# A change to a kernel

A Trainium2 kernel in raw Bass. Each change is traced through the code before it is run; then its result is given, and at the end why.

## The inputs

From the reference program:

~~~python
kernel_name = 'mk_conv_preact_d2_conv_nchw512_r4_0d3fc5'
~~~

The reference program's inputs, by name, type and shape:

~~~text
x: float32 [16, 128, 16, 16]
L0_conv_g_norm: float32 [128]
L0_conv_q_w1: float32 [128, 128]
L0_conv_q_dw: float32 [128, 1, 3, 3]
L0_conv_k_w1: float32 [128, 128]
L0_conv_k_dw: float32 [128, 1, 3, 3]
L0_conv_v_w1: float32 [128, 128]
L0_conv_v_dw: float32 [128, 1, 3, 3]
L0_conv_out_w: float32 [128, 128]
L0_conv_g_out: float32 [128]
L1_conv_w_qkv: float32 [384, 128]
L1_conv_w_dw: float32 [384, 1, 5, 5]
L1_conv_w_pw: float32 [384, 8, 1, 1]
L1_conv_w_proj: float32 [128, 256]
L1_conv_bn_gamma: float32 [128]
L1_conv_bn_beta: float32 [128]
L1_conv_bn_mean: float32 [128]
L1_conv_bn_var: float32 [128]
~~~

## The kernel

This version passes the check below. Parts that the changes do not touch are left out, as marked.

~~~python
from contextlib import ExitStack
import concourse.bass as bass
from concourse import mybir
F32 = mybir.dt.float32
F32R = mybir.dt.float32r
I32 = mybir.dt.int32
ALU = mybir.AluOpType
ACT = mybir.ActivationFunctionType
AX = mybir.AxisListType
P = 128
C = 128
B, HH, WW = 16, 16, 16
NPOS = HH * WW
PAIRS = B // 2
PC = 2 * NPOS
XL, XH = 4, 4
CG = 8
NG = 3 * C // CG
GT = C // CG
HD0 = 16
HD1 = 8
NH1 = C // HD1
# ... lines 23 to 25 left out
PAD = 16
FRONT1 = 11
CONV_BANKS = 2, 0
EARLY = 2
GN1 = ((0, 2, 8), (2, 5, 11), (5, 8, 14))
TSLOTS = 4
EPS = 1e-5
ATT_EPS = 1e-15
RSQRT_MAGIC = 1597463007.0
NEWTON = 3
def conv_blocks_kernel(nc, x, g_norm, q_w1, q_dw, k_w1, k_dw, v_w1, v_dw, out_w, g_out,
                       w_qkv, w_dw, w_pw, w_proj, bn_gamma, bn_beta, bn_mean, bn_var, out):
    ctx = ExitStack()
    with ctx:
        def sb(name, shape, dt=F32):
            return ctx.enter_context(nc.sbuf_tensor(name, shape, dt))
        def sem(name):
            return ctx.enter_context(nc.semaphore(name))
# ... lines 44 to 47 left out
        cpos = sb("cpos", [P, 3, PAIRS, XL, C])
        tband = sb("tband", [P, TSLOTS, K1 * C])
        taps1 = sb("taps1", [P, NG * K1 * PITCH1])
        ring_v = sb("ring_v", [P, 2, 2, XL, C + 1])
# ... lines 52 to 66 left out
        mask_b = sb("mask_b", [P, 2])
# ... lines 68 to 94 left out
        with nc.sbuf_tensor("rings", [P, 5, 2, PC], F32) as rings:
            ring_a, ring_b, ring_c, ring_d, ring_e = (rings[:, n] for n in range(5))
        band_parts = sb("band_parts", [P, TSLOTS, 2, K1 * C], F32R)
        with nc.sbuf_tensor("taps0", [P, NG * K0 * PITCH0], F32) as taps0:
            pass
        cin_parts = sb("cin_parts", [P, TSLOTS, 2, B * HH], F32R)
        bank = [ctx.enter_context(nc.psum_tensor(f"bank{n}", [P, 512], F32)) for n in range(8)]
# ... lines 102 to 132 left out
        s_tb = sem("band_ready")
        s_hi = sem("high_parts_ready")
        s_lo = sem("low_parts_ready")
        s_grp = sem("conv_groups_done")
        s_ce = sem("conv_banks_free")
        s_qs = sem("a_q_shifted")
        s_qe = sem("a_q_exp")
        s_qn = sem("a_q_normed")
        s_kq = sem("a_kq_transposed")
        s_kn = sem("a_k_max_ready")
        s_ke = sem("a_k_exp_ready")
        s_qc = sem("a_q_channel_major")
        s_kt = sem("a_k_back_transposed")
        s_kp = sem("a_k_pos_major")
        s_vm = sem("a_v_masked")
        s_cx = sem("a_ctx_done")
        s_cm = sem("a_ctx_masked")
        s_o = sem("a_attn_done")
        s_th = sem("a_tanh_ready")
        s_sl = sem("a_silu_ready")
        s_pr = sem("a_proj_done")
        s_zt = sem("a_z_transposed")
        s_x1 = sem("x1_ready")
        s_xg1 = sem("b_xg_ready")
        s_q1 = sem("b_q_ready")
        s_k1 = sem("b_k_ready")
        s_v1 = sem("b_v_ready")
        s_kv = sem("b_kv_done")
        s_kvm = sem("b_kv_masked")
        s_qt1 = sem("b_q_transposed")
        s_qc1 = sem("b_q_channel_major")
        s_num = sem("b_attn_done")
        s_div = sem("b_attn_divided")
        s_ot = sem("b_attn_transposed")
        s_half = sem("b_attn_channel_major")
        s_fin = sem("b_proj_done")
        s_y = sem("y_ready")
        s_yp = sem("y_natural")
        s_out = [sem(f"out_stored_{n}") for n in ("even", "odd")]
        block = ctx.enter_context(nc.Block())
        def tile(t, xl):
            return t[:, xl * P:(xl + 1) * P]
        def image(t, b):
            return t.rearrange("p (n y b) -> p n y b", b=2, y=HH)[:, :, :, b]
        def image3(t, b):
            return t.rearrange("p (l h y b) -> p l h y b", l=XL, h=XH, b=2)[:, :, :, :, b]
        def natural(t):
            return t.rearrange("p (y h l) -> p l h y", h=XH, l=XL)
        def head_q(h):
            return cpos[:, 0, :, :, h * HD0:(h + 1) * HD0].rearrange("p i x d -> p (i x) d")
        @block.sync
        def _(sp):
            for n in range(4):
                sp.dma_start(xin[:, n * 1024:(n + 1) * 1024].rearrange("p (b n) -> p b n", b=4),
                             x[4 * n:4 * n + 4].rearrange("b c h w -> c b (h w)")).then_inc(s_x[n], 16)
            for zrow, taps, ks, ready, done in ((zrow0, taps0, K0, s_z0, s_t0), (zrow1, taps1, K1, s_z1, s_t1)):
                sp.wait_ge(ready, 1)
                for xi in range(WW):
                    o = PAD + ks // 2 - xi
                    sp.dma_start(taps[CG * xi:CG * (xi + 1), :],
                                 zrow[:, o:o + taps.shape[1]]).then_inc(done, 16)
            for i in range(PAIRS):
                sp.wait_ge(s_yp, i + 1)
                sp.dma_start(out[2 * i:2 * i + 2].rearrange("b c h w -> c b (h w)"),
                             ring_b[:, i % 2, :].rearrange("p (b n) -> p b n", b=2)).then_inc(s_out[i % 2], 16)
            for n in range(2):
                sp.wait_ge(s_out[n], 16 * PAIRS // 2)
        @block.gpsimd
        def _(pool):
            g = nc.gpsimd
            links = [0]
            def link(ins):
                links[0] += 1
                ins.then_inc(s_pool, 1)
                pool.wait_ge(s_pool, links[0])
# ... lines 208 to 211 left out
            def block_diagonal(m, w):
                mw = m[:, :].rearrange("p (n w) -> p n w", w=w)
                link(g.affine_select(out=mw, in_=mw, compare_op=ALU.is_ge, fill=0.0, base=0,
                                     pattern=[[-w, P // w], [0, w]], channel_multiplier=1))
                return g.affine_select(out=mw, in_=mw, compare_op=ALU.is_ge, fill=0.0, base=w - 1,
                                       pattern=[[w, P // w], [0, w]], channel_multiplier=-1)
# ... lines 218 to 224 left out
            def layernorm(n):
# ... lines 226 to 228 left out
                if n >= 1:
                    pool.wait_ge(s_ln, n)
                g.tensor_scalar(less, mean, -1.0, 1.0, ALU.mult, ALU.mult)
                link(g.tensor_scalar(w, var, EPS, 1.0, ALU.add, ALU.mult))
                link(g.tensor_scalar(y.bitcast(I32), w.bitcast(I32), -0.5, RSQRT_MAGIC, ALU.mult, ALU.add))
                for k in range(NEWTON):
                    link(g.tensor_tensor(out=t, in0=y, in1=y, op=ALU.mult))
                    link(g.tensor_tensor(out=t, in0=t, in1=w, op=ALU.mult))
                    link(g.tensor_scalar(t, t, -0.5, 1.5, ALU.mult, ALU.add))
                    if k == NEWTON - 1 and n >= 2:
                        pool.wait_ge(s_nrm, n - 1)
                    link(g.tensor_tensor(out=y if k < NEWTON - 1 else scale, in0=t, in1=y, op=ALU.mult))
                g.tensor_tensor(out=ln_b[:, n % 2, :], in0=less, in1=scale, op=ALU.mult).then_inc(s_ln, 1)
            for i in range(PAIRS):
                layernorm(i)
# ... lines 244 to 246 left out
            with pool.Fori(0, NG // TSLOTS) as it:
                for j in range(TSLOTS):
                    pool.wait_ge(s_grp, it * TSLOTS + (j + 1))
                    src = d0[:, bass.ds(it * TSLOTS + j, 1), :, 0:WW].rearrange("p g k n -> p (g k) n")
                    g.tensor_tensor(out=tband[:, j, 0:K0 * C].rearrange("p (k x o) -> p k x o", k=K0, o=CG),
                                    in0=src.unsqueeze(3).broadcast_to([P, K0, WW, CG]),
                                    in1=mask_c[:, :].unsqueeze(1).unsqueeze(1).broadcast_to([P, K0, WW, CG]),
                                    op=ALU.mult).then_inc(s_tb, 1)
            def mask_v(i, ready):
                for b in range(2):
                    last = g.tensor_scalar(ring_v[:, i % 2, b, :, 0:C], cpos[:, 2, i], mask_b[:, b:b + 1], 1.0,
                                           ALU.mult, ALU.mult)
                last.then_inc(ready, 1)
            pool.wait_ge(s_ce, 2 + NG // 2)
            for step in range(PAIRS + 4):
                if step < PAIRS:
                    if step >= 2:
                        pool.wait_ge(s_cx, step - 1)
                    mask_v(step, s_vm)
                if 0 <= step - 4 < PAIRS:
                    layernorm(PAIRS + step - 4)
            pool.wait_ge(s_t1, 16 * WW)
            pool.wait_ge(s_wte, 2)
            d1 = taps1[:, :].rearrange("p (h t k n) -> p h t k n", t=3, k=K1, n=PITCH1)
            pwv = pw[:, :, :].rearrange("p (h t) o -> p h t o", t=3)
            for t in range(3):
                with pool.Fori(0, GT // TSLOTS) as it:
                    for j in range(TSLOTS):
                        pool.wait_ge(s_lo, it * TSLOTS + (t * GT + j + 1))
                        src = d1[:, bass.ds(it * TSLOTS + j, 1), t, :, 0:WW].rearrange("p h k n -> p (h k) n")
                        w = pwv[:, bass.ds(it * TSLOTS + j, 1), t, :]
                        g.tensor_tensor(out=tband[:, j, :].rearrange("p (k x o) -> p k x o", k=K1, o=CG),
                                        in0=src.unsqueeze(3).broadcast_to([P, K1, WW, CG]),
                                        in1=w.unsqueeze(1).broadcast_to([P, K1, WW, CG]),
                                        op=ALU.mult).then_inc(s_tb, 1)
            pool.wait_ge(s_ce, 2 + NG)
            for i in range(PAIRS):
                pool.wait_ge(s_kv, PAIRS + i - 1)
                mask_v(i, s_v1)
        @block.scalar
        def _(act):
            a = nc.scalar
            for n, w in enumerate((q_w1, k_w1, v_w1, out_w)):
                act.dma_start(wst[n], w).then_inc(s_w0, 16)
            act.dma_start(vecs[:, 0:1], g_norm.rearrange("(c a) -> c a", a=1)).then_inc(s_w0, 16)
            for t, w in enumerate((q_dw, k_dw, v_dw)):
                n = GT * K0 * K0
                act.dma_start(dwst0[:, t * n:(t + 1) * n].rearrange("c (g k) -> c g k", g=GT),
                              w.rearrange("(g c) a h w -> c g (a h w)", c=CG)).then_inc(s_dw, 16)
            act.dma_start(dwst1.rearrange("c (g k) -> c g k", g=NG),
                          w_dw.rearrange("(g c) a h w -> c g (a h w)", c=CG)).then_inc(s_dw, 16)
            act.dma_start(cflat[:, W0 + 4 * C:W0 + 7 * C].rearrange("p (t c) -> p t c", t=3),
                          w_qkv.rearrange("(t p) c -> p t c", t=3)).then_inc(s_w, 16)
            act.dma_start(wproj, w_proj).then_inc(s_w, 16)
            act.dma_start(pwst, w_pw.rearrange("(t p) c h w -> p t (c h w)", t=3)).then_inc(s_w, 16)
            for n, vec in enumerate((g_out, bn_gamma, bn_beta, bn_mean, bn_var)):
                act.dma_start(vecs[:, n + 1:n + 2], vec.rearrange("(c a) -> c a", a=1)).then_inc(s_w, 16)
            act.wait_ge(s_ident, 1)
            a.activation(kneg[:, 0:1], ident[:, 0:1], ACT.Exp)
            act.wait_ge(s_wt, 1)
            act.wait_ge(s_w0, 16 * 5)
            a.activation(w0t[:, :], bank[0][:, 0:3 * C], ACT.Copy, scale=vecs[:, 0:1])
            a.mul(owt[:, :], bank[0][:, 3 * C:4 * C], 0.5).then_inc(s_wte, 1)
            def normed(n, src, dst):
                act.wait_ge(s_ln, n + 1)
                for xl in range(XL):
                    last = a.activation(tile(dst, xl), tile(src, xl), ACT.Identity,
                                        scale=ln_s[:, n % 2, xl:xl + 1], bias=ln_b[:, n % 2, xl:xl + 1])
                last.then_inc(s_nrm, 1)
            def xg(i):
                if i >= 2:
                    act.wait_ge(s_xgt, i - 1)
                for b in range(2):
                    n = 2 * i + b
                    last = a.activation(image3(ring_a[:, i % 2, :], b), natural(xin[:, n * NPOS:(n + 1) * NPOS]),
                                        ACT.Identity, scale=gn_s[:, n:n + 1], bias=gn_b[:, n:n + 1])
                last.then_inc(s_xg, 1)
            def front_normed(i):
                if i >= 2:
                    act.wait_ge(s_nrm_t, i - 1)
                normed(i, bank[i % 2][:, :], ring_b[:, i % 2, :])
            def xn(i):
                act.wait_ge(s_nrm_t, i + 1)
                if i >= 2:
                    act.wait_ge(s_qkv, 3 * (i - 1))
                a.copy(ring_c[:, i % 2, :], bank[2 + i % 2][:, :]).then_inc(s_xn, 1)
            act.wait_ge(s_gn, 1)
            xg(0)
# ... lines 335 to 353 left out
            def k_exp(i):
                act.wait_ge(s_kn, i + 1)
                if i >= 2:
                    act.wait_ge(s_kt, i - 1)
                for b in range(2):
                    n = 2 * i + b
                    last = a.activation(image(ring_a[:, i % 2, :], b), image(bank[0][:, :], b), ACT.Exp,
                                        bias=kneg[:, n:n + 1], accum_out=ksum[:, n:n + 1])
                last.then_inc(s_ke, 1)
            def q_out(i):
                if i >= 2:
                    act.wait_ge(s_o, i - 1)
                a.copy(ring_b[:, i % 2, :], bank[1][:, :]).then_inc(s_qc, 1)
            def k_out(i):
                act.wait_ge(s_kt, i + 1)
                if i >= 2:
                    act.wait_ge(s_cx, i - 1)
                a.copy(ring_c[:, i % 2, :], bank[2][:, :]).then_inc(s_kp, 1)
            def tanh(i):
                act.wait_ge(s_o, i + 1)
                if i >= 2:
                    act.wait_ge(s_pr, i - 1)
                a.activation(ring_d[:, i % 2, :], bank[4][:, :], ACT.Tanh, scale=0.5).then_inc(s_th, 1)
            def z_normed(i):
                if i >= 2:
                    act.wait_ge(s_zt, i - 1)
                normed(PAIRS + i, bank[5 + i % 2][:, :], ring_e[:, i % 2, :])
            def xg1(i):
                act.wait_ge(s_gn, 3 + [i < i1 for i0, i1, _ in GN1].index(True))
                act.wait_ge(s_kt, PAIRS) if i < 2 else act.wait_ge(s_qkv, 3 * PAIRS + 3 * (i - 1))
                for b in range(2):
                    n = 2 * i + b
                    last = a.activation(image(ring_a[:, i % 2, :], b), image(xres[:, i, :], b),
                                        ACT.Identity, scale=gn_s[:, n:n + 1], bias=gn_b[:, n:n + 1])
                last.then_inc(s_xg1, 1)
            def front1(i):
                act.wait_ge(s_cin, 3 * PAIRS + 3 * i + 1)
                act.wait_ge(s_o, PAIRS) if i < 2 else act.wait_ge(s_qt1, i - 1)
                a.activation(ring_b[:, i % 2, :], bank[0][:, :], ACT.Relu).then_inc(s_q1, 1)
                act.wait_ge(s_cin, 3 * PAIRS + 3 * i + 2)
                act.wait_ge(s_cx, PAIRS) if i < 2 else act.wait_ge(s_kv, i - 1)
                a.activation(ring_c[:, i % 2, :], bank[1][:, :], ACT.Relu).then_inc(s_k1, 1)
                act.wait_ge(s_cin, 3 * PAIRS + 3 * i + 3)
                for b in range(2):
                    last = a.activation(ring_v[:, i % 2, b, :, 0:C],
                                        bank[2][:, :].rearrange("p (x c) -> p x c", x=XL),
                                        ACT.Copy, scale=mask_b[:, b:b + 1])
                last.then_inc(s_v1, 1)
            def q_out1(n):
                act.wait_ge(s_qt1, n + 1)
                act.wait_ge(s_pr, PAIRS) if n < 2 else act.wait_ge(s_num, n - 1)
                a.activation(ring_d[:, n % 2, :].rearrange("p (b n y) -> p b n y", b=2, y=HH),
                             bank[3][:, :].rearrange("p (n y b) -> p b n y", b=2, y=HH),
                             ACT.Copy if n < PAIRS else ACT.Relu).then_inc(s_qc1, 1)
            def half_out(i):
                act.wait_ge(s_ot, i + 1)
                a.copy(half0[:, i, :], bank[7][:, :]).then_inc(s_half, 1)
            def high_parts(g):
                if g < TSLOTS:
                    act.wait_ge((s_qt1, s_kv, s_num, s_ot)[g], PAIRS)
                else:
                    act.wait_ge(s_grp, NG + g + 1)
                act.wait_ge(s_cin, 6 * PAIRS)
                a.copy(cin_parts[:, g % TSLOTS, 0, :], cin[:, g, :])
                act.wait_ge(s_tb, NG + g + 1)
                a.copy(band_parts[:, g % TSLOTS, 0, :], tband[:, g % TSLOTS, :]).then_inc(s_hi, 1)
            for step in range(FRONT1 + PAIRS + 4):
                if 0 <= step - 3 < PAIRS:
                    tanh(step - 3)
                if 0 <= step - 1 < PAIRS:
                    q_out(step - 1)
                if 0 <= step - 5 < PAIRS:
                    z_normed(step - 5)
                if 0 <= step - 1 < PAIRS:
                    k_out(step - 1)
                if step < PAIRS:
                    k_exp(step)
                n = step - FRONT1
                if 0 <= n - 1 < PAIRS:
                    q_out1(n - 1)
                if 0 <= n - 4 < PAIRS:
                    half_out(n - 4)
                if 0 <= n < PAIRS:
                    front1(n)
                if 0 <= n + 1 < PAIRS:
                    xg1(n + 1)
                if 0 <= n - PAIRS - 1 < EARLY:
                    high_parts(n - PAIRS - 1)
            for g in range(EARLY, NG):
                high_parts(g)
            def k_relu(i):
                act.wait_ge(s_kv, PAIRS + i - 1)
                a.activation(ring_c[:, i % 2, :], cpos[:, 1, i].rearrange("p x c -> p (x c)"),
                             ACT.Relu).then_inc(s_k1, 1)
            def half1_out(i):
                act.wait_ge(s_ot, PAIRS + i + 1)
                if i >= 2:
                    act.wait_ge(s_fin, i - 1)
                a.copy(ring_a[:, i % 2, :], bank[7][:, :]).then_inc(s_half, 1)
            def y_out(i):
                act.wait_ge(s_y, i + 1)
                if i >= 2:
                    act.wait_ge(s_out[i % 2], 16 * (i // 2))
                for b in range(2):
                    last = a.copy(natural(ring_b[:, i % 2, b * NPOS:(b + 1) * NPOS]), image3(xres[:, i, :], b))
                last.then_inc(s_yp, 1)
            act.wait_ge(s_ce, 2 + NG)
            for step in range(PAIRS + 4):
                if 0 <= step - 4 < PAIRS:
                    y_out(step - 4)
                if 0 <= step - 2 < PAIRS:
                    half1_out(step - 2)
                if step < PAIRS:
                    k_relu(step)
                    q_out1(PAIRS + step)
        @block.vector
        def _(dve):
            v = nc.vector
            links = [0]
            def link(ins, meanwhile=None):
                links[0] += 1
                n = links[0]
                ins.then_inc(s_chain, 1)
                if meanwhile:
                    meanwhile.pop(0)()
                dve.wait_ge(s_chain, n)
            def rsqrt(dst, var, n, work=None):
                w, y, t = newt[:, 0, 0:n], newt[:, 1, 0:n], newt[:, 2, 0:n]
                link(v.tensor_scalar(w, var, EPS, None, ALU.add), work)
                link(v.tensor_scalar(y.bitcast(I32), w.bitcast(I32), -0.5, RSQRT_MAGIC, ALU.mult, ALU.add), work)
                for k in range(NEWTON):
                    link(v.tensor_tensor(t, y, y, ALU.mult), work)
                    link(v.scalar_tensor_tensor(out=t, in0=t, scalar=-0.5, in1=w, op0=ALU.mult, op1=ALU.mult), work)
                    link(v.scalar_tensor_tensor(out=y if k < NEWTON - 1 else dst, in0=t, scalar=1.5, in1=y,
                                                op0=ALU.add, op1=ALU.mult), work)
            def tap_rows():
                dve.wait_ge(s_dw, 16 * 4)
                for n, (zrow, st, ks, pitch, ready) in enumerate(((zrow0, dwst0, K0, PITCH0, s_z0),
                                                                  (zrow1, dwst1, K1, PITCH1, s_z1))):
                    dve.wait_ge(s_zero, n + 1)
                    rows = zrow[:, PAD:PAD + NG * ks * pitch].rearrange("c (r n) -> c r n", n=pitch)
                    v.tensor_copy(rows[:, :, 0:ks],
                                  st.rearrange("c (r k) -> c r k", k=ks)[:, :, ::-1]).then_inc(ready, 1)
            def small_masks():
                v.tensor_reduce(mask_c[:, :], ident[:, :].rearrange("p (j o) -> p o j", o=CG), op=ALU.add, axis=AX.X)
                link(v.tensor_reduce(mask_b[:, :], ident[:, :].rearrange("p (h y b) -> p b h y", h=XH, b=2),
                                     op=ALU.add, axis=AX.XY))
                for s in range(2):
                    for xl in range(XL):
                        last = v.tensor_copy(ring_v[:, s, :, xl, C], mask_b[:, :])
                last.then_inc(s_mask, 1)
            def fold_batchnorm():
                dve.wait_ge(s_w, 16 * 8)
                for t in range(3):
                    v.tensor_copy(pwrep[:, t], pwst[:, t, :].unsqueeze(1).broadcast_to([P, WW, CG]))
                rsqrt(bn_inv[:, :], vecs[:, 5:6], 1)
                link(v.tensor_tensor(bn_bias[:, :], bn_inv[:, :], vecs[:, 2:3], ALU.mult))
                v.tensor_scalar(wproj, wproj, bn_bias[:, :], None, ALU.mult).then_inc(s_bnw, 1)
                link(v.tensor_tensor(bn_inv[:, :], bn_bias[:, :], vecs[:, 4:5], ALU.mult))
                v.tensor_tensor(bn_bias[:, :], vecs[:, 3:4], bn_inv[:, :], ALU.subtract)
            def gn_aggregate(c, b0, n):
                for b in range(b0, b0 + n):
                    last = v.bn_aggr(gmv[:, b, :], gstats[:, b, :])
                last.then_inc(s_gnv, 1)
            def gn_variance(c, b0, n, ps):
                m, d = gtmp[:, 0, 0:n], gtmp[:, 1, 0:n]
                dve.wait_ge(s_gnp, 2 * c + 1)
                dve.wait_ge(s_gnv, 2 * c + 1)
                link(v.tensor_copy(m, ps[:, 0:n]))
                link(v.tensor_tensor(d, gmv[:, b0:b0 + n, 0], m, ALU.subtract))
                link(v.tensor_tensor(d, d, d, ALU.mult))
                v.tensor_tensor(gmv[:, b0:b0 + n, 1], gmv[:, b0:b0 + n, 1], d, ALU.add).then_inc(s_gnv, 1)
            def gn_scale(c, b0, n, ps, work=None):
                dve.wait_ge(s_gnp, 2 * c + 2)
                link(v.tensor_copy(gtmp[:, 2, 0:n], ps[:, B:B + n]))
                rsqrt(gn_s[:, b0:b0 + n], gtmp[:, 2, 0:n], n, work)
                v.scalar_tensor_tensor(out=gn_b[:, b0:b0 + n], in0=gtmp[:, 0, 0:n], scalar=-1.0,
                                       in1=gn_s[:, b0:b0 + n], op0=ALU.mult, op1=ALU.mult).then_inc(s_gn, 1)
            def tile_stats(n, src, xl):
                if xl == 0:
                    if n >= 1:
                        dve.wait_ge(s_lmv, n)
                    dve.wait_ge(s_xgt, n + 1) if n < PAIRS else dve.wait_ge(s_pr, n - PAIRS + 1)
                return v.bn_stats(lstats[:, xl, :], tile(src, xl))
            def moments(n, src, work, begun=0):
                for xl in range(begun, XL):
                    last = tile_stats(n, src, xl)
                link(last, work)
                if n >= 2:
                    dve.wait_ge(s_ln, n - 1)
                for xl in range(XL):
                    last = v.bn_aggr(lmv[:, n % 2, xl, :], lstats[:, xl, :])
                last.then_inc(s_lmv, 1)
            def conv_in(t, i, ps):
                v.transpose(cin[:, t * GT:(t + 1) * GT, 32 * i:32 * i + 32],
                            ps[:, :].rearrange("p (x g c) -> p g x c", x=XL, c=CG)).then_inc(s_cin, 1)
            def x_stats(b0, b1):
                for b in range(b0, b1):
                    if b % 4 == 0:
                        dve.wait_ge(s_x[b // 4], 16)
                    last = v.bn_stats(gstats[:, b, :], xin[:, b * NPOS:(b + 1) * NPOS])
                return last
# ... lines 556 to 563 left out
                    def unit(t, i=step - 3):
                        u = 3 * i + t
                        dve.wait_ge(s_qkv, u + 1)
                        conv_in(t, i, bank[4 + u % 4])
# ... lines 568 to 586 left out
            def conv_out(n):
                dve.wait_ge(s_grp, TSLOTS + 2 * (n + 1))
                for j in range(2):
                    t, g = divmod((2 * n + j) % NG, GT)
                    last = v.transpose(cpos[:, t, :, :, g * CG:(g + 1) * CG],
                                       bank[CONV_BANKS[n // (NG // 2)] + n % 2][:, j * B * HH:(j + 1) * B * HH])
                last.then_inc(s_ce, 1)
            def over_head(t):
                return t[:, :].unsqueeze(2).broadcast_to([P, PAIRS * XL, HD0])
            def q_shift(h):
                dve.wait_ge(s_ce, 2 + h + 1)
                if h:
                    dve.wait_ge(s_qs, h)
                link(v.tensor_reduce(qmax[:, :], head_q(h), op=ALU.max, axis=AX.X))
                v.tensor_tensor(head_q(h), head_q(h), over_head(qmax), ALU.subtract).then_inc(s_qs, 1)
            def q_scale(h):
                dve.wait_ge(s_qe, h + 1)
                if h:
                    dve.wait_ge(s_qn, h)
                link(v.tensor_reduce(qsum[:, :], head_q(h), op=ALU.add, axis=AX.X))
                link(v.reciprocal(qsum[:, :], qsum[:, :]))
                v.tensor_tensor(head_q(h), head_q(h), over_head(qsum), ALU.mult).then_inc(s_qn, 1)
            def k_max(i):
                dve.wait_ge(s_kq, i + 1)
                v.tensor_reduce(kneg[:, 2 * i:2 * i + 2],
                                bank[0][:, :].rearrange("p (n y b) -> p b n y", b=2, y=HH),
                                op=ALU.max, axis=AX.XY, negate=True).then_inc(s_kn, 1)
# ... lines 614 to 624 left out
            def ctx_mask(i):
                dve.wait_ge(s_ke, i + 1)
                link(v.reciprocal(krec[:, 2 * i:2 * i + 2], ksum[:, 2 * i:2 * i + 2]))
                dve.wait_ge(s_cx, i + 1)
                if i >= 2:
                    dve.wait_ge(s_o, i - 1)
                for b in range(2):
                    last = v.scalar_tensor_tensor(
                        out=ctxm[:, i % 2, b, 0:C], in0=bank[3][:, b * C:(b + 1) * C],
                        scalar=krec[:, 2 * i + b:2 * i + b + 1], in1=mask16[:, :], op0=ALU.mult, op1=ALU.mult)
                last.then_inc(s_cm, 1)
            def silu(i):
                dve.wait_ge(s_th, i + 1)
                v.scalar_tensor_tensor(out=ring_d[:, i % 2, :], in0=ring_d[:, i % 2, :], scalar=1.0,
                                       in1=bank[4][:, :], op0=ALU.add, op1=ALU.mult).then_inc(s_sl, 1)
            def x1(i):
                dve.wait_ge(s_zt, i + 1)
                dve.wait_ge(s_xp, i + 1)
                v.scalar_tensor_tensor(out=xres[:, i, :], in0=bank[7][:, :], scalar=vecs[:, 1:2],
                                       in1=xres[:, i, :], op0=ALU.mult, op1=ALU.add).then_inc(s_x1, 1)
            def x1_stats(i):
                dve.wait_ge(s_x1, i + 1)
                for b in range(2):
                    last = v.bn_stats(gstats[:, 2 * i + b, :], image(xres[:, i, :], b))
                for c, (i0, i1, _) in enumerate(GN1):
                    if i == i1 - 1:
                        link(last)
                        gn_aggregate(2 + c, 2 * i0, 2 * (i1 - i0))
            def kv_mask(n):
                dve.wait_ge(s_kv, n + 1)
                dve.wait_ge(s_o, PAIRS) if n < 2 else dve.wait_ge(s_num, n - 1)
                for b in range(2):
                    o = b * (C + 1)
                    v.tensor_tensor(ctxm[:, n % 2, b, 0:C], bank[4][:, o:o + C], mask8[:, :], ALU.mult)
                    last = v.tensor_scalar(ctxm[:, n % 2, b, C:C + NH1],
                                           mask8[:, :].rearrange("p (h d) -> p h d", d=HD1)[:, :, 0],
                                           bank[4][:, o + C:o + C + 1], None, ALU.mult)
                last.then_inc(s_kvm, 1)
            def attn_div(n):
                dve.wait_ge(s_num, n + 1)
                dve.wait_ge(s_zt, PAIRS) if n < 2 else dve.wait_ge(s_ot, n - 1)
                s = n % 2
                tiles = [bank[5 + b][:, 0:2 * (C + NH1)].rearrange("p (j c) -> p j c", j=2) for b in range(2)]
                for b in range(2):
                    last = v.tensor_scalar(den[:, s, b, :, :], tiles[b][:, :, C:C + NH1], ATT_EPS, None, ALU.add)
                link(last)
                dv = den[:, s, :, :, :].rearrange("p b j h -> p (b j h)")
                link(v.reciprocal(dv, dv))
                for b in range(2):
                    last = v.tensor_tensor(
                        ring_e[:, s, 2 * b * C:2 * (b + 1) * C].rearrange("p (j h d) -> p j h d", j=2, d=HD1),
                        tiles[b][:, :, 0:C].rearrange("p j (h d) -> p j h d", d=HD1),
                        den[:, s, b, :, :].unsqueeze(3).broadcast_to([P, 2, NH1, HD1]), ALU.mult)
                last.then_inc(s_div, 1)
            dve.sem_inc(s_lo, TSLOTS)
            for step in range(FRONT1 + PAIRS + 3):
                work = []
                n = step - FRONT1
                if 0 <= step - 6 < PAIRS:
                    work.append(lambda: x1(step - 6))
                begun = 0
                for c, (i0, i1, at) in enumerate(GN1):
                    if step == at + 1 + (c == 0):
                        if 0 <= step - 4 < PAIRS:
                            begun = XL - 1
                            work[0:0] = [lambda xl=xl: tile_stats(PAIRS + step - 4, bank[5 + step % 2][:, :], xl)
                                         for xl in range(begun)]
                        gn_scale(2 + c, 2 * i0, 2 * (i1 - i0), gn_sums[c], work)
# ... lines 693 to 703 left out
                    k_max(step)
                if 0 <= n - 3 < PAIRS:
                    attn_div(n - 3)
                if 0 <= n - 2 < PAIRS:
                    kv_mask(n - 2)
                for c, (i0, i1, at) in enumerate(GN1):
                    if step == at:
                        gn_variance(2 + c, 2 * i0, 2 * (i1 - i0), gn_sums[c])
                if 0 <= n < PAIRS:
                    for t in range(3):
                        dve.wait_ge(s_qkv, 3 * PAIRS + 3 * n + t + 1)
                        conv_in(t, n, bank[t])
            def low_parts(g):
                if g >= TSLOTS:
                    dve.wait_ge(s_grp, NG + g + 1)
                dve.wait_ge(s_hi, g + 1)
                for part, whole in ((cin_parts, cin[:, g, :]), (band_parts, tband[:, g % TSLOTS, :])):
                    last = v.tensor_tensor(part[:, g % TSLOTS, 1, :], whole,
                                           part[:, g % TSLOTS, 0, :].bitcast(F32), ALU.subtract)
                last.then_inc(s_lo, 1)
            for g in range(3):
                low_parts(g)
            for n in range(NG // 2, NG):
                for g in (2 * (n - NG // 2) + 3, 2 * (n - NG // 2) + 4):
                    if g < NG:
                        low_parts(g)
                conv_out(n)
            def y(i):
                dve.wait_ge(s_fin, i + 1)
                for b in range(2):
                    r = image(xres[:, i, :], b)
                    last = v.scalar_tensor_tensor(
                        out=r, in0=bank[2][:, b * NPOS:(b + 1) * NPOS].rearrange("p (n y) -> p n y", y=HH),
                        scalar=bn_bias[:, :], in1=r, op0=ALU.add, op1=ALU.add)
                last.then_inc(s_y, 1)
            for step in range(PAIRS + 3):
                if 0 <= step - 3 < PAIRS:
                    y(step - 3)
                if 0 <= step - 1 < PAIRS:
                    attn_div(PAIRS + step - 1)
                if step < PAIRS:
                    kv_mask(PAIRS + step)
        @block.tensor
        def _(pe):
            t_ = nc.tensor
            def transposes(dst, src):
                for xl in range(XL):
                    last = t_.transpose(tile(dst, xl), src(xl), ident[:, :])
                return last
            def product(dst, stationary, moving, start=True, stop=True):
                return t_.matmul(dst, stationary, moving, start=start, stop=stop, skip_group_check=True)
            def gn_mean(c, k, b0, n, ps):
                pe.wait_ge(s_gnv, 2 * c + k + 1)
                product(ps[:, B * k:B * k + n], mean4[:, :], gmv[:, b0:b0 + n, k]).then_inc(s_gnp, 1)
            pe.wait_ge(s_const, 1)
            for k in range(2):
# ... lines 760 to 762 left out
            for n in range(4):
                last = t_.transpose(tile(bank[0], n), wst[n], ident[:, :])
            last.then_inc(s_wt, 1)
            pe.wait_ge(s_wte, 1)
            for step in range(PAIRS + 3):
                if step < PAIRS:
                    i = step
                    pe.wait_ge(s_xg, i + 1)
                    if i >= 2:
                        pe.wait_ge(s_nrm, i - 1)
                    transposes(bank[i % 2], lambda xl: tile(ring_a[:, i % 2, :], xl)).then_inc(s_xgt, 1)
                if 0 <= step - 2 < PAIRS:
                    i = step - 2
                    pe.wait_ge(s_nrm, i + 1)
                    if i >= 2:
                        pe.wait_ge(s_xn, i - 1)
                    transposes(bank[2 + i % 2], lambda xl: tile(ring_b[:, i % 2, :], xl)).then_inc(s_nrm_t, 1)
                if 0 <= step - 3 < PAIRS:
                    i = step - 3
                    pe.wait_ge(s_xn, i + 1)
                    for t in range(3):
# ... lines 784 to 788 left out
                        for xl in range(XL):
                            last = product(tile(bank[4 + u % 4], xl), tile(ring_c[:, i % 2, :], xl),
                                           w0t[:, t * C:(t + 1) * C])
                        last.then_inc(s_qkv, 1)
# ... lines 793 to 807 left out
            def conv0(it0, it1):
                order = [K0 // 2] + [k for k in range(K0) if k != K0 // 2]
                with pe.Fori(it0, it1) as it:
                    for j in range(TSLOTS):
# ... lines 812 to 814 left out
                        if j % 2 == 0:
                            pe.wait_ge(s_ce, it * 2 + (j // 2 + 1))
                        pe.wait_ge(s_tb, it * TSLOTS + (j + 1))
                        for k in order:
                            dy = k - K0 // 2
                            lo, hi = max(0, -dy), min(HH, HH - dy)
                            last = product(dst[:, :, 2 * lo:2 * hi], tband[:, j, k * C:(k + 1) * C],
                                           src[:, :, 2 * (lo + dy):2 * (hi + dy)],
                                           start=k == K0 // 2, stop=k == order[-1])
                        last.then_inc(s_grp, 1)
            def conv_in_parts():
                order = [K1 // 2] + [k for k in range(K1) if k != K1 // 2]
                with pe.Fori(0, NG // TSLOTS) as it:
                    for j in range(TSLOTS):
                        dst = bank[j // 2][:, (j % 2) * B * HH:(j % 2 + 1) * B * HH].rearrange("p (i n) -> p i n", i=PAIRS)
                        if j % 2 == 0:
                            pe.wait_ge(s_ce, it * 2 + (NG // 2 + j // 2 + 1))
                        for q_band, q_in in ((0, 0), (0, 1), (1, 0)):
                            if (q_band, q_in) == (0, 0):
                                pe.wait_ge(s_hi, it * TSLOTS + (j + 1))
                            elif q_in:
                                pe.wait_ge(s_lo, it * TSLOTS + (TSLOTS + j + 1))
                            src = cin_parts[:, j, q_in, :].rearrange("p (i n) -> p i n", i=PAIRS)
                            for k in order:
                                dy = k - K1 // 2
                                lo, hi = max(0, -dy), min(HH, HH - dy)
                                last = product(dst[:, :, 2 * lo:2 * hi],
                                               band_parts[:, j, q_band, k * C:(k + 1) * C],
                                               src[:, :, 2 * (lo + dy):2 * (hi + dy)],
                                               start=(q_band, q_in, k) == (0, 0, K1 // 2),
                                               stop=q_band == 1 and k == order[-1])
                        last.then_inc(s_grp, 1)
            def kq_transpose(i):
                if i == 0:
                    pe.wait_ge(s_ce, 2 + 2 * GT // 2)
                    pe.wait_ge(s_qn, C // HD0)
                    pe.wait_ge(s_wte, 2)
                else:
                    pe.wait_ge(s_ke, i)
                    pe.wait_ge(s_qc, i)
                transposes(bank[0], lambda xl: cpos[:, 1, i, xl])
                transposes(bank[1], lambda xl: cpos[:, 0, i, xl]).then_inc(s_kq, 1)
            pe.sem_inc(s_grp, TSLOTS)
            pe.sem_inc(s_ce, 2)
            pe.wait_ge(s_nrm, PAIRS)
            pe.wait_ge(s_cin, 3 * PAIRS)
# ... lines 861 to 863 left out
            def k_back(i):
                pe.wait_ge(s_ke, i + 1)
                if i == 0:
                    pe.wait_ge(s_ce, 2 + NG // 2)
                if i >= 1:
                    pe.wait_ge(s_kp, i)
                transposes(bank[2], lambda xl: tile(ring_a[:, i % 2, :], xl)).then_inc(s_kt, 1)
            def context(i):
                pe.wait_ge(s_kp, i + 1)
                pe.wait_ge(s_vm, i + 1)
                if i >= 1:
                    pe.wait_ge(s_cm, i)
                for xl in range(XL):
                    last = product(bank[3][:, 0:2 * C], tile(ring_c[:, i % 2, :], xl), ring_v[:, i % 2, :, xl, 0:C],
                                   start=xl == 0, stop=xl == XL - 1)
                last.then_inc(s_cx, 1)
            def attend(i):
                pe.wait_ge(s_cm, i + 1)
                pe.wait_ge(s_qc, i + 1)
                if i >= 1:
                    pe.wait_ge(s_sl, i)
                for b in range(2):
                    last = product(image(bank[4][:, :], b), ctxm[:, i % 2, b, 0:C], image(ring_b[:, i % 2, :], b))
                last.then_inc(s_o, 1)
            def project(i):
                pe.wait_ge(s_sl, i + 1)
                if i >= 2:
                    pe.wait_ge(s_nrm, PAIRS + i - 1)
                for xl in range(XL):
                    last = product(tile(bank[5 + i % 2], xl), tile(ring_d[:, i % 2, :], xl), owt[:, :])
                last.then_inc(s_pr, 1)
            def z_transpose(i):
                pe.wait_ge(s_nrm, PAIRS + i + 1)
                if i >= 1:
                    pe.wait_ge(s_x1, i)
                transposes(bank[7], lambda xl: tile(ring_e[:, i % 2, :], xl)).then_inc(s_zt, 1)
            def qkv1(i):
                pe.wait_ge(s_xg1, i + 1)
                w = w1t[:, :].rearrange("p (h t e) -> p t h e", t=3, e=HD1)
                for t, (free, free0) in enumerate(((s_q1, s_qc), (s_k1, s_kp), (s_v1, s_kp))):
                    if i == 0:
                        pe.wait_ge(s_ke, PAIRS)
                        pe.wait_ge(free0, PAIRS)
                    else:
                        pe.wait_ge(free, i)
                    for xl in range(XL):
                        last = product(tile(bank[t], xl), tile(ring_a[:, i % 2, :], xl), w[:, t])
                    last.then_inc(s_qkv, 1)
            def q_transpose1(n, src):
                if n == 0:
                    pe.wait_ge(s_cm, PAIRS)
                else:
                    pe.wait_ge(s_qc1, n)
                transposes(bank[3], src).then_inc(s_qt1, 1)
            def kv_product(n):
                pe.wait_ge(s_k1, n + 1)
                pe.wait_ge(s_v1, n + 1)
                if n == 0:
                    pe.wait_ge(s_gn, 4)
                else:
                    pe.wait_ge(s_kvm, n)
                for xl in range(XL):
                    last = product(bank[4][:, 0:2 * (C + 1)], tile(ring_c[:, n % 2, :], xl), ring_v[:, n % 2, :, xl, :],
                                   start=xl == 0, stop=xl == XL - 1)
                last.then_inc(s_kv, 1)
            def attend1(n):
                pe.wait_ge(s_kvm, n + 1)
                pe.wait_ge(s_qc1, n + 1)
                if n == 0:
                    pe.wait_ge(s_nrm, 2 * PAIRS)
                else:
                    pe.wait_ge(s_div, n)
                for b in range(2):
                    for j in range(2):
                        last = product(bank[5 + b][:, j * (C + NH1):(j + 1) * (C + NH1)],
                                       tile(ring_d[:, n % 2, :], 2 * b + j), ctxm[:, n % 2, b, :])
                last.then_inc(s_num, 1)
            def o_transpose(n):
                pe.wait_ge(s_div, n + 1)
                if n == 0:
                    pe.wait_ge(s_gn, 5)
                else:
                    pe.wait_ge(s_half, n)
                transposes(bank[7], lambda xl: tile(ring_e[:, n % 2, :], xl)).then_inc(s_ot, 1)
            for step in range(FRONT1 + PAIRS + 4):
                n = step - FRONT1
                for c, (i0, i1, at) in enumerate(GN1):
                    if c and step == at + 1:
                        gn_mean(2 + c, 1, 2 * i0, 2 * (i1 - i0), gn_sums[c])
                if 0 <= step - 6 < PAIRS:
                    z_transpose(step - 6)
                if 0 <= step - 4 < PAIRS:
                    project(step - 4)
                if 0 <= step - 3 < PAIRS:
                    attend(step - 3)
                if 0 <= step - 2 < PAIRS:
                    context(step - 2)
                if 0 <= step - 1 < PAIRS:
                    k_back(step - 1)
                if 1 <= step < PAIRS:
                    kq_transpose(step)
                for c, (i0, i1, at) in enumerate(GN1):
                    if step == at:
                        pe.wait_ge((s_ke, s_sl, s_x1)[c], PAIRS)
                        gn_mean(2 + c, 0, 2 * i0, 2 * (i1 - i0), gn_sums[c])
                if 0 <= n - 3 < PAIRS:
                    attend1(n - 3)
                if 0 <= n - 2 < PAIRS:
                    kv_product(n - 2)
                if 0 <= n - 1 < PAIRS:
                    pe.wait_ge(s_q1, n)
                    q_transpose1(n - 1, lambda xl: tile(ring_b[:, (n - 1) % 2, :], xl))
                if step == GN1[0][2] + 1:
                    gn_mean(2, 1, 0, 2 * GN1[0][1], gn_sums[0])
                if 0 <= n - 4 < PAIRS:
                    o_transpose(n - 4)
                if 0 <= n < PAIRS:
                    qkv1(n)
            pe.wait_ge(s_v1, PAIRS)
            conv_in_parts()
            def final(i):
                pe.wait_ge(s_half, PAIRS + i + 1)
                if i >= 1:
                    pe.wait_ge(s_y, i)
                product(bank[2][:, :], wpt[:, 0, :], half0[:, i, :], stop=False)
                product(bank[2][:, :], wpt[:, 1, :], ring_a[:, i % 2, :], start=False).then_inc(s_fin, 1)
            pe.wait_ge(s_ce, 2 + NG)
            for step in range(PAIRS + 3):
                if 0 <= step - 3 < PAIRS:
                    final(step - 3)
                if 0 <= step - 2 < PAIRS:
                    o_transpose(PAIRS + step - 2)
                if 0 <= step - 1 < PAIRS:
                    attend1(PAIRS + step - 1)
                if step < PAIRS:
                    q_transpose1(PAIRS + step, lambda xl: cpos[:, 0, step, xl])
                    kv_product(PAIRS + step)
_INS = ["x", "L0_conv_g_norm", "L0_conv_q_w1", "L0_conv_q_dw", "L0_conv_k_w1", "L0_conv_k_dw", "L0_conv_v_w1",
        "L0_conv_v_dw", "L0_conv_out_w", "L0_conv_g_out", "L1_conv_w_qkv", "L1_conv_w_dw", "L1_conv_w_pw",
        "L1_conv_w_proj", "L1_conv_bn_gamma", "L1_conv_bn_beta", "L1_conv_bn_mean", "L1_conv_bn_var"]
def kernel(**inputs):
    import numpy as _np
    import concourse.bacc as _bacc
    from concourse import mybir as _mybir
    from concourse.bass_utils import run_bass_kernel_spmd as _run
    nc = _bacc.Bacc("TRN2", target_bir_lowering=False, num_devices=1)
    arrays, args = {}, []
    for name in _INS:
        a = _np.ascontiguousarray(inputs[name])
        arrays[f"in_{name}_dram"] = a
        args.append(nc.dram_tensor(f"in_{name}_dram", a.shape, _mybir.dt.from_np(a.dtype), kind="ExternalInput").ap())
    shape = inputs["x"].shape
    args.append(nc.dram_tensor("out_dram", shape, _mybir.dt.float32, kind="ExternalOutput").ap())
    conv_blocks_kernel(nc, *args)
    r = _run(nc, [arrays], core_ids=[0])
    return r.results[0]["out_dram"]
~~~

## The check

Each version is built for the chip and then run in the instruction-level simulator with its race detector on. The run must end, and the outputs must be finite and agree with the reference within bounds. A version can fail by a data race, a semaphore race, a deadlock, NaN or inf, wrong values, a read of memory that it has not written, or a refusal by the build. The simulator fills memory that was never written with NaN and refuses most reads of bytes that still belong to an earlier tile.

## Change 1, to the kernel above

~~~diff
--- before.py
+++ after.py
@@ -280,7 +280,7 @@
                                         in1=w.unsqueeze(1).broadcast_to([P, K1, WW, CG]),
                                         op=ALU.mult).then_inc(s_tb, 1)
             pool.wait_ge(s_ce, 2 + NG)
-            for i in range(PAIRS):
+            for i in range(1, PAIRS):
                 pool.wait_ge(s_kv, PAIRS + i - 1)
                 mask_v(i, s_v1)
         @block.scalar
@@ -439,12 +439,15 @@
                     xg1(n + 1)
                 if 0 <= n - PAIRS - 1 < EARLY:
                     high_parts(n - PAIRS - 1)
+            def k_relu(i):
+                if i == 0:
+                    act.wait_ge(s_ce, 2 + NG // 2 + 2 * GT // 2)
+                k = cpos[:, 1, i].rearrange("p x c -> p (x c)")
+                a.activation(k, k, ACT.Relu).then_inc(s_k1, 1)
             for g in range(EARLY, NG):
                 high_parts(g)
-            def k_relu(i):
-                act.wait_ge(s_kv, PAIRS + i - 1)
-                a.activation(ring_c[:, i % 2, :], cpos[:, 1, i].rearrange("p x c -> p (x c)"),
-                             ACT.Relu).then_inc(s_k1, 1)
+                if 0 <= g - (2 * GT + 5) < PAIRS:
+                    k_relu(g - (2 * GT + 5))
             def half1_out(i):
                 act.wait_ge(s_ot, PAIRS + i + 1)
                 if i >= 2:
@@ -457,14 +460,13 @@
                 for b in range(2):
                     last = a.copy(natural(ring_b[:, i % 2, b * NPOS:(b + 1) * NPOS]), image3(xres[:, i, :], b))
                 last.then_inc(s_yp, 1)
-            act.wait_ge(s_ce, 2 + NG)
+            act.wait_ge(s_grp, TSLOTS + 2 * NG)
             for step in range(PAIRS + 4):
                 if 0 <= step - 4 < PAIRS:
                     y_out(step - 4)
                 if 0 <= step - 2 < PAIRS:
                     half1_out(step - 2)
                 if step < PAIRS:
-                    k_relu(step)
                     q_out1(PAIRS + step)
         @block.vector
         def _(dve):
@@ -728,6 +730,11 @@
                     if g < NG:
                         low_parts(g)
                 conv_out(n)
+            dve.wait_ge(s_ce, 2 + NG)
+            dve.wait_ge(s_kv, PAIRS - 1)
+            for b in range(2):
+                last = v.tensor_scalar(ring_v[:, 0, b, :, 0:C], cpos[:, 2, 0], mask_b[:, b:b + 1], None, ALU.mult)
+            last.then_inc(s_v1, 1)
             def y(i):
                 dve.wait_ge(s_fin, i + 1)
                 for b in range(2):
@@ -915,7 +922,7 @@
                 else:
                     pe.wait_ge(s_qc1, n)
                 transposes(bank[3], src).then_inc(s_qt1, 1)
-            def kv_product(n):
+            def kv_product(n, k):
                 pe.wait_ge(s_k1, n + 1)
                 pe.wait_ge(s_v1, n + 1)
                 if n == 0:
@@ -923,7 +930,7 @@
                 else:
                     pe.wait_ge(s_kvm, n)
                 for xl in range(XL):
-                    last = product(bank[4][:, 0:2 * (C + 1)], tile(ring_c[:, n % 2, :], xl), ring_v[:, n % 2, :, xl, :],
+                    last = product(bank[4][:, 0:2 * (C + 1)], k(xl), ring_v[:, n % 2, :, xl, :],
                                    start=xl == 0, stop=xl == XL - 1)
                 last.then_inc(s_kv, 1)
             def attend1(n):
@@ -969,7 +976,7 @@
                 if 0 <= n - 3 < PAIRS:
                     attend1(n - 3)
                 if 0 <= n - 2 < PAIRS:
-                    kv_product(n - 2)
+                    kv_product(n - 2, lambda xl: tile(ring_c[:, n % 2, :], xl))
                 if 0 <= n - 1 < PAIRS:
                     pe.wait_ge(s_q1, n)
                     q_transpose1(n - 1, lambda xl: tile(ring_b[:, (n - 1) % 2, :], xl))
@@ -981,15 +988,18 @@
                     qkv1(n)
             pe.wait_ge(s_v1, PAIRS)
             conv_in_parts()
-            def final(i):
-                pe.wait_ge(s_half, PAIRS + i + 1)
+            def final_first(i):
                 if i >= 1:
                     pe.wait_ge(s_y, i)
                 product(bank[2][:, :], wpt[:, 0, :], half0[:, i, :], stop=False)
+            def final(i):
+                pe.wait_ge(s_half, PAIRS + i + 1)
                 product(bank[2][:, :], wpt[:, 1, :], ring_a[:, i % 2, :], start=False).then_inc(s_fin, 1)
-            pe.wait_ge(s_ce, 2 + NG)
+            final_first(0)
             for step in range(PAIRS + 3):
                 if 0 <= step - 3 < PAIRS:
+                    if step > 3:
+                        final_first(step - 3)
                     final(step - 3)
                 if 0 <= step - 2 < PAIRS:
                     o_transpose(PAIRS + step - 2)
@@ -997,7 +1007,7 @@
                     attend1(PAIRS + step - 1)
                 if step < PAIRS:
                     q_transpose1(PAIRS + step, lambda xl: cpos[:, 0, step, xl])
-                    kv_product(PAIRS + step)
+                    kv_product(PAIRS + step, lambda xl: cpos[:, 1, step, xl])
 _INS = ["x", "L0_conv_g_norm", "L0_conv_q_w1", "L0_conv_q_dw", "L0_conv_k_w1", "L0_conv_k_dw", "L0_conv_v_w1",
         "L0_conv_v_dw", "L0_conv_out_w", "L0_conv_g_out", "L1_conv_w_qkv", "L1_conv_w_dw", "L1_conv_w_pw",
         "L1_conv_w_proj", "L1_conv_bn_gamma", "L1_conv_bn_beta", "L1_conv_bn_mean", "L1_conv_bn_var"]
~~~

### Trace

1. The hunks, in order.
- Pool: the final `mask_v` loop starts at `i=1`. It touches `ring_v`, `s_kv`, `s_v1`.
- ACT: `k_relu` works in place on `cpos[:, 1, i]`, runs inside the `high_parts` loop for g = 37..44, and waits `s_ce` 2+24+16 = 42 at i=0. Its `s_kv` wait is gone.
- ACT: the tail gate becomes `s_grp` 4+96 = 100 instead of `s_ce` 50.
- DVE: after the `conv_out` loop it waits `s_ce` 50 and `s_kv` 7, writes `ring_v[:, 0]`, and increments `s_v1`.
- PE: `kv_product(n, k)` takes its stationary operand from a function.
- PE: `final` is split. `final_first(0)` runs right after `conv_in_parts()`, and `s_ce` 50 is removed there.
- PE: the tail products read `cpos[:, 1, step]`.

2. Constants: PAIRS = 8, NG = 48, GT = 16, TSLOTS = 4. `s_ce` starts with 2 and `s_grp` with 4 (`pe.sem_inc`). `s_lo` starts with 4 (`dve.sem_inc`).

3. Does the `k_relu` gate cover all k channels? `conv_out(n)` handles flat groups 2n and 2n+1 modulo 48, so n = 24..31 write t=0, n = 32..39 write t=1, and n = 40..47 write t=2. `s_ce` = 42 means 40 `conv_out` calls, n = 0..39. All of `cpos[:, 1]` is written, and later calls write only t=2. The first-phase PE reads of `cpos[:, 1]` precede these overwrites. This closes on `act.wait_ge(s_ce, 2 + NG // 2 + 2 * GT // 2)`.

4. Can that wait deadlock? At g=37 ACT has issued `high_parts(0..37)`. `conv_out(39)` waits `s_grp` 84, which is 80 groups, or second-phase groups 0..31. PE group 31 needs `s_hi` 32 and `s_lo` 36, plus `s_ce` 40 from `it=7, j=2`. DVE before `conv_out(39)` performs low parts up to 34, needing `s_hi` 35 and `s_grp` 83 (group 30). ACT has already supplied `s_hi` 38 by then. There is no cycle. The last k_relu is at g=44, inside 2..47.

5. `s_k1`: `front1` gives 1..8 and `k_relu` gives 9..16, all from ACT. ACT is a strict FIFO by the Trainium skill's PSUM page. PE `kv_product(8)` waits 9 and `kv_product(15)` waits 16, so each sees its own relu. The operand `cpos[:, 1, step, xl]` is [128, 128] fp32 SBUF, of the same form as the transpose operands. In the front loop `lambda xl: tile(ring_c[:, n % 2, :], xl)` uses n where the product is n-2. The parity is equal and the lambda is called at once.

6. PE tail without `s_ce` 50. `q_transpose1(8, cpos[:, 0, 0])` reads t=0. The last `s_ce` wait in `conv_in_parts` is it=11, j=2: 22+24+2 = 48, so `conv_out` through n=45 is done, including n = 24..31. Bank 3 is guarded by `s_qc1` 8. Closed.

7. `final_first(0)` writes bank 2. Second-phase convolutions use `bank[j // 2]`, banks 0 and 1, and `CONV_BANKS[1]` is 0. The last earlier use of bank 2 is `qkv1(7)` with t=2, read by `front1(7)`, and `pe.wait_ge(s_v1, PAIRS)` orders that read. No other tail matmul enters bank 2 between the two products, so its accumulation bits survive until `start=False`. For i >= 1, `pe.wait_ge(s_y, i)` precedes the rewrite.
`half0[:, 0]` comes from `half_out(0)`. ACT issues `half_out(7)` at n=11, before `high_parts(2)`, and PE waits `s_hi` up to 48. The writer of `wpt` is left out, so nothing is decided about it here.

8. ACT gate `s_grp` 100: all 96 groups are complete, so PE has finished reading `band_parts`, which may share bytes with the rings. PE group 47 also required `s_lo` 52, which puts `low_parts(47)` before it. `q_out1(8)`, `half1_out` and `y_out` therefore write freed bytes. ACT does not read t=2, nor t=1 beyond what its own 42 gate covered.

9. DVE's new write: `ring_v[:, 0, b, :, 0:C]` is [128, 4, 128] from `cpos[:, 2, 0]` with a per-partition scalar, all SBUF, an ordinary tensor_scalar. The last reader of slot 0 is `kv_product(6)`, which makes `s_kv` 7, and `dve.wait_ge(s_kv, PAIRS - 1)` covers it. DVE's own writes to t=2 are covered by `s_ce` 50. The write itself is ordered.

10. Who raises `s_v1` in the tail? ACT brings it to 8. DVE adds one for slot 0 and Pool adds seven, for i = 1..7. What holds back Pool's first? `pool.wait_ge(s_ce, 2 + NG)`, then for i=1 `pool.wait_ge(s_kv, PAIRS + i - 1)`, which is 8. `kv_product(7)` in the front loop already made `s_kv` = 8, before the second convolution. So Pool's i=1 starts once `s_ce` is 50, and DVE's slot 0 starts once `s_ce` is 50 and `s_kv` is at least 7. Both are released by the same event. Pool has no wait on `s_v1` or on the new DVE instruction.

11. What does PE's wait mean then? `kv_product(8)` has `pe.wait_ge(s_v1, n + 1)` = 9 and reads `ring_v[:, 0]`. The increment 8→9 can be DVE's (slot 0 ready) or Pool's from `mask_v(1, s_v1)` (slot 1 ready, slot 0 possibly unwritten). Before the change both came from Pool, in loop order, i=0 first. `pe.wait_ge(s_k1, 9)` says nothing about DVE's slot 0 write. `pe.wait_ge(s_kvm, 8)` concerns an earlier DVE mask. Nothing else orders the slot 0 write before the read.

12. Does speed close it? DVE's two tensor_scalars will probably finish before Pool's, so values may well be right in the simulated timing. That is no ordering, however, and the race detector is on. For n=9, PE waits 10. Pool's i=2 waits `s_kv` 9, which follows `kv_product(8)`. If that product ran on Pool's increment, the ambiguity carries on until DVE's arrives; if on DVE's, later waits are in order.

13. Weighing. Gates at `s_ce` 42 and `s_grp` 100, and the early bank 2 product, hold on the printed lines. The fault is the shared `s_v1`: two engines increment it unordered, and either can satisfy the wait for 9. The read of `ring_v[:, 0]` against DVE's write is the data-race face of the same fault, but the root and first meeting point is the wait that different increments can meet. Since the ordering is absent on every schedule while wrong values need an unlikely one, the forecast is a semaphore race on `s_v1` at `kv_product(8)`.

Verdict before the run: it fails with a semaphore race (chance of passing: 6 in 100).

### Result

The version failed with a semaphore race.

~~~text
SemaphoreRace: PE (I-4317) waits for semaphore $159 b_v_ready >= 9, which can be met by Pool (I-997) (incremented it to 9) and also by DVE (I-3027) (incremented it to 10): on hardware the wait may pass after either.
~~~

## Trying a fix

Steps 10 and 11 found this: `b_v_ready` is `s_v1`; PE's wait for 9 is `kv_product(8)`, and the message has Pool reach 9 and DVE 10. The repair must order Pool's first tail increment after DVE's; a wait in Pool keeps the work split.

~~~diff
--- before.py
+++ after.py
@@ -281,4 +281,5 @@
                                         op=ALU.mult).then_inc(s_tb, 1)
             pool.wait_ge(s_ce, 2 + NG)
+            pool.wait_ge(s_v1, PAIRS + 1)
             for i in range(1, PAIRS):
                 pool.wait_ge(s_kv, PAIRS + i - 1)
~~~

ACT's eight increments precede the second convolution, so only DVE can bring `s_v1` to 9. Pool's seven follow that count, giving 10 to 16, and each PE wait has one source. DVE's instruction needs only `s_ce` 50 and `s_kv` 7, neither from Pool's tail, so no cycle arises. What remains is a fault the first one hid, such as the left-out writer of `wpt` read by `final_first(0)`; that risk is small. Chance of passing: 91 in 100.

The patched version passed the check.

The pass bears out that ordering Pool's increments of `s_v1` after DVE's removes the race; PE's wait for 9 does not wait for Pool. The patched version was not run on a chip. It cures the fault but orders more than needed: Pool's mask of slot 1 can no longer overlap DVE's of slot 0. "The repair must order Pool's first tail increment after DVE's" is too strong: PE's wait for slot 0 only needs a count that Pool cannot supply. The forecast's remark on `wpt` was a guess at left-out lines.

## Why change 1 failed

For a wait for at least a count, an increment that the wait did not count but that could also meet it is safe only if it is ordered after the wait or after the increments that the wait counted; here Pool's and DVE's had neither order. Before the change Pool alone raised the count in the tail, slot 0 first.

The result on a chip could be wrong: the code lets PE read slot 0 before DVE has written it, and the Trainium skill's architecture page says that engines synchronize only through semaphores.

The trace in hindsight. The forecast was right, and steps 10 and 11 decided it.

Step 12 is false in "DVE's two tensor_scalars will probably finish before Pool's": the message has Pool's increment come first. Step 13 repeats it in "wrong values need an unlikely one": the order that lets PE pass early is the one that this run took.

The patched version keeps the gates at `s_ce` 42 and `s_grp` 100 and the early bank 2 product, and the check accepts them. Step 7 left the writer of `wpt` open because its lines are left out; the patched version shows no fault there under the check.

To carry over. When one iteration of a producer loop moves to another engine but keeps the loop's counting semaphore, check whether the remaining iterations can raise the count first; if nothing orders those increments after the moved one or after the consumer's wait, the consumer's threshold does not identify which buffer is ready.
